# Reassigned PSUM banks and reordered prologue of the fused non-local block and attention kernel, with an earlier theta sum in the steady loop

A Trainium2 kernel in raw Bass, reviewed for correctness before it was run.

## The reference

~~~python
import numpy as np
import jax
import jax.numpy as jnp
def _softmax(x, axis=-1):
    return jax.nn.softmax(x, axis=axis)
def _gelu(x):
    return jax.nn.gelu(x, approximate=True)
def _silu(x):
    return jax.nn.silu(x)
def _sigmoid(x):
    return jax.nn.sigmoid(x)
def _layernorm(x, axis=-1, eps=1e-5):
    m = jnp.mean(x, axis=axis, keepdims=True)
    v = jnp.var(x, axis=axis, keepdims=True)
    return (x - m) / jnp.sqrt(v + eps)
def _scatter_add(tgt, idx, src, axis=0):
    return tgt.at[idx].add(src)
def _segment_sum(src, seg, n):
    return jax.ops.segment_sum(src, seg, n)
kernel_name = 'mk_conv_seq_d2_conv_nchw256_258f44'
def setup_inputs(seed: int = 0):
    np.random.seed(seed)
    _w = jnp.asarray
    def _rec_inputs():
        import jax
        import jax.numpy as jnp
        _gk = jax.random.key(seed)
        x = -0.0002928 + 1 * jax.random.normal(jax.random.fold_in(_gk, 1), (4, 256, 64, 64), jnp.float32)
        return x
    x = _rec_inputs()
    def _L0_conv_setup():
        import jax, jax.numpy as jnp
        import numpy as np
        B, C, CI, H, W = (4, 256, 128, 64, 64)
        BN_EPS = 1e-05
        key = jax.random.key(seed)
        ks = jax.random.split(key, 11)
        s_in = 1.0 / np.sqrt(C)
        s_mid = 1.0 / np.sqrt(CI)
        return {'x': jax.random.normal(ks[0], (B, C, H, W), jnp.float32), 'theta_w': jax.random.normal(ks[1], (CI, C), jnp.float32) * s_in, 'theta_b': jax.random.normal(ks[2], (CI,), jnp.float32) * s_in, 'phi_w': jax.random.normal(ks[3], (CI, C), jnp.float32) * s_in, 'phi_b': jax.random.normal(ks[4], (CI,), jnp.float32) * s_in, 'g_w': jax.random.normal(ks[5], (CI, C), jnp.float32) * s_in, 'g_b': jax.random.normal(ks[6], (CI,), jnp.float32) * s_in, 'w_w': jax.random.normal(ks[7], (C, CI), jnp.float32) * s_mid, 'w_b': jax.random.normal(ks[8], (C,), jnp.float32) * s_mid, 'gamma': jax.random.normal(ks[9], (C,), jnp.float32) * 0.1 + 1.0, 'beta': jax.random.normal(ks[10], (C,), jnp.float32) * 0.1}
    _L0_conv_all = _L0_conv_setup()
    _L0_conv_in = {k: v for k, v in _L0_conv_all.items() if k in ('theta_w', 'theta_b', 'phi_w', 'phi_b', 'g_w', 'g_b', 'w_w', 'w_b', 'gamma', 'beta', )}
    del _L0_conv_all
    def _L1_conv_setup():
        import jax, jax.numpy as jnp
        import numpy as np
        B, C, H, W = (8, 256, 64, 64)
        def conv1x1(x, w, b):
            return jnp.einsum('oc,nchw->nohw', w, x) + b[None, :, None, None]
        def maxpool2(x):
            return jax.lax.reduce_window(x, -jnp.inf, jax.lax.max, (1, 1, 2, 2), (1, 1, 2, 2), 'VALID')
        key = jax.random.key(seed)
        ks = jax.random.split(key, 10)
        d = C // 8
        dv = C // 2
        s = 0.05
        return {'x': jax.random.normal(ks[0], (B, C, H, W), jnp.float32), 'theta_w': jax.random.normal(ks[1], (d, C), jnp.float32) * s, 'theta_b': jax.random.normal(ks[2], (d,), jnp.float32) * s, 'phi_w': jax.random.normal(ks[3], (d, C), jnp.float32) * s, 'phi_b': jax.random.normal(ks[4], (d,), jnp.float32) * s, 'g_w': jax.random.normal(ks[5], (dv, C), jnp.float32) * s, 'g_b': jax.random.normal(ks[6], (dv,), jnp.float32) * s, 'out_w': jax.random.normal(ks[7], (C, dv), jnp.float32) * s, 'out_b': jax.random.normal(ks[8], (C,), jnp.float32) * s, 'gamma': jnp.array([0.3], jnp.float32)}
    _L1_conv_all = _L1_conv_setup()
    _L1_conv_in = {k: v for k, v in _L1_conv_all.items() if k in ('theta_w', 'theta_b', 'phi_w', 'phi_b', 'g_w', 'g_b', 'out_w', 'out_b', 'gamma', )}
    del _L1_conv_all
    return {
        "x": x,
        "L0_conv_theta_w": _L0_conv_in["theta_w"],
        "L0_conv_theta_b": _L0_conv_in["theta_b"],
        "L0_conv_phi_w": _L0_conv_in["phi_w"],
        "L0_conv_phi_b": _L0_conv_in["phi_b"],
        "L0_conv_g_w": _L0_conv_in["g_w"],
        "L0_conv_g_b": _L0_conv_in["g_b"],
        "L0_conv_w_w": _L0_conv_in["w_w"],
        "L0_conv_w_b": _L0_conv_in["w_b"],
        "L0_conv_gamma": _L0_conv_in["gamma"],
        "L0_conv_beta": _L0_conv_in["beta"],
        "L1_conv_theta_w": _L1_conv_in["theta_w"],
        "L1_conv_theta_b": _L1_conv_in["theta_b"],
        "L1_conv_phi_w": _L1_conv_in["phi_w"],
        "L1_conv_phi_b": _L1_conv_in["phi_b"],
        "L1_conv_g_w": _L1_conv_in["g_w"],
        "L1_conv_g_b": _L1_conv_in["g_b"],
        "L1_conv_out_w": _L1_conv_in["out_w"],
        "L1_conv_out_b": _L1_conv_in["out_b"],
        "L1_conv_gamma": _L1_conv_in["gamma"],
    }
def reference(x, L0_conv_theta_w, L0_conv_theta_b, L0_conv_phi_w, L0_conv_phi_b, L0_conv_g_w, L0_conv_g_b, L0_conv_w_w, L0_conv_w_b, L0_conv_gamma, L0_conv_beta, L1_conv_theta_w, L1_conv_theta_b, L1_conv_phi_w, L1_conv_phi_b, L1_conv_g_w, L1_conv_g_b, L1_conv_out_w, L1_conv_out_b, L1_conv_gamma):
    import jax
    import jax.numpy as jnp
    def _L0_conv_ref(x, theta_w, theta_b, phi_w, phi_b, g_w, g_b, w_w, w_b, gamma, beta):
        import jax, jax.numpy as jnp
        import numpy as np
        B, C, CI, H, W = (4, 256, 128, 64, 64)
        BN_EPS = 1e-05
        b, c, h, w = x.shape
        n = h * w
        xf = x.reshape(b, c, n)
        theta_x = jnp.einsum('ic,bcn->bni', theta_w, xf) + theta_b
        phi_x = jnp.einsum('ic,bcn->bin', phi_w, xf) + phi_b[None, :, None]
        g_x = jnp.einsum('ic,bcn->bni', g_w, xf) + g_b
        f = jnp.einsum('bni,bim->bnm', theta_x, phi_x) / n
        y = jnp.einsum('bnm,bmi->bni', f, g_x)
        y = y.transpose(0, 2, 1).reshape(b, theta_w.shape[0], h, w)
        wy = jnp.einsum('ci,bihw->bchw', w_w, y) + w_b[None, :, None, None]
        mean = jnp.mean(wy, axis=(0, 2, 3), keepdims=True)
        var = jnp.var(wy, axis=(0, 2, 3), keepdims=True)
        wy_bn = (wy - mean) * jax.lax.rsqrt(var + BN_EPS)
        wy_bn = wy_bn * gamma[None, :, None, None] + beta[None, :, None, None]
        return wy_bn + x
    def _L1_conv_ref(x, theta_w, theta_b, phi_w, phi_b, g_w, g_b, out_w, out_b, gamma):
        import jax, jax.numpy as jnp
        import numpy as np
        B, C, H, W = (8, 256, 64, 64)
        def conv1x1(x, w, b):
            return jnp.einsum('oc,nchw->nohw', w, x) + b[None, :, None, None]
        def maxpool2(x):
            return jax.lax.reduce_window(x, -jnp.inf, jax.lax.max, (1, 1, 2, 2), (1, 1, 2, 2), 'VALID')
        n, c, h, w = x.shape
        N, M = (h * w, h // 2 * (w // 2))
        theta = conv1x1(x, theta_w, theta_b).reshape(n, c // 8, N).transpose(0, 2, 1)
        phi = maxpool2(conv1x1(x, phi_w, phi_b)).reshape(n, c // 8, M)
        energy = jnp.einsum('nid,ndj->nij', theta, phi)
        attention = jax.nn.softmax(energy, axis=-1)
        g = maxpool2(conv1x1(x, g_w, g_b)).reshape(n, c // 2, M)
        out = jnp.einsum('ncj,nij->nci', g, attention)
        out = out.reshape(n, c // 2, h, w)
        out = conv1x1(out, out_w, out_b)
        return gamma * out + x
    def _gn(v, G=32, eps=1e-5):
        B_, C_, H_, W_ = v.shape
        g = v.reshape(B_, G, C_ // G, H_, W_)
        m = jnp.mean(g, axis=(2, 3, 4), keepdims=True)
        s = jnp.var(g, axis=(2, 3, 4), keepdims=True)
        return ((g - m) / jnp.sqrt(s + eps)).reshape(v.shape)
    def _ln_c(v, eps=1e-6):
        m = jnp.mean(v, axis=1, keepdims=True)
        s = jnp.var(v, axis=1, keepdims=True)
        return (v - m) / jnp.sqrt(s + eps)
    def _ln_t(v, eps=1e-5):
        m = jnp.mean(v, axis=-1, keepdims=True)
        s = jnp.var(v, axis=-1, keepdims=True)
        return (v - m) / jnp.sqrt(s + eps)
    def _to_tokens(v):
        B_, C_, H_, W_ = v.shape
        return v.reshape(B_, C_, H_ * W_).transpose(0, 2, 1)
    def _from_tokens(t, like):
        B_, C_, H_, W_ = like.shape
        return t.transpose(0, 2, 1).reshape(B_, C_, H_, W_)
    x = _L0_conv_ref(x, L0_conv_theta_w, L0_conv_theta_b, L0_conv_phi_w, L0_conv_phi_b, L0_conv_g_w, L0_conv_g_b, L0_conv_w_w, L0_conv_w_b, L0_conv_gamma, L0_conv_beta)
    x = _L1_conv_ref(x, L1_conv_theta_w, L1_conv_theta_b, L1_conv_phi_w, L1_conv_phi_b, L1_conv_g_w, L1_conv_g_b, L1_conv_out_w, L1_conv_out_b, L1_conv_gamma)
    return x
_drawn_inputs = setup_inputs
def setup_inputs(seed=0):
    import zlib
    import numpy as np
    out = dict(_drawn_inputs(seed))
    spreads = {}
    factors = {'L0_conv_theta_b': 6.361,
     'L0_conv_w_b': 8.0,
     'L1_conv_theta_b': 8.0,
     'L1_conv_phi_b': 8.0,
     'L1_conv_g_b': 8.0,
     'L1_conv_out_b': 5.643}
    for name, (base, spread) in spreads.items():
        noise = np.random.default_rng([zlib.crc32(name.encode()), seed]).standard_normal(out[name].shape)
        drawn = base * np.exp(spread * noise) if base else spread * noise
        out[name] = jnp.asarray(drawn.astype(out[name].dtype))
    for name, factor in factors.items():
        out[name] = (out[name] * factor).astype(out[name].dtype)
    return out
~~~

## The kernel before

This version passed the check below.

Parts that the change does not touch are left out, as marked.

~~~python
from contextlib import ExitStack
import concourse.bass as bass
from concourse import mybir
F32 = mybir.dt.float32
F32R = mybir.dt.float32r
ALU = mybir.AluOpType
ACT = mybir.ActivationFunctionType
AX = mybir.AxisListType
P = 128
B, C, HW = 4, 256, 4096
W_IMG = 64
KT = C // P
CH = 512
NC = HW // CH
NP = B * NC
TL = CH // P
J = HW // 4
JC = J // P
D = C // 8
DV = C // 2
W1 = 2 * D + DV
PCH = CH // 4
NS = NP * TL
LEAD = 11
AHEAD = 2 * TL
LAG = 2
BN_EPS = 1e-5
EXP_LN_SET = 6
XRING = 8
XTR = 4
XSR = LEAD + 2
GPRING = 4
# ... lines 33 to 37 left out
O_WPG, O_WT, O_WTT, O_WWT, O_WW, O_EW, O_WO, O_BGB, O_END = \
    [O_CST + o for o in (0, 512, 768, 1024, 1280, 1536, 2432, 2688, 2816)]
O_V, O_SU, O_SW, O_JUNK = 0, 1040, 1488, 1744
EW = C + W1
XG = C + DV
W_XH, W_XL, W_GH, W_GL, W_TA, W_TB, W_SET = 0, KT * C, 2 * KT * C, 2 * KT * C + KT * DV, 2 * KT * XG, 2 * KT * XG + KT * P, 2 * KT * XG + 2 * KT * P
W_X = W_GH
S_M, S_TB, S_Q, S_CW, S_WB, S_CB, S_MU, S_DEV, S_VAR, S_S, S_D, S_FB, S_BT, S_BG, S_GB, S_RT, S_AM, S_ONE, S_W = \
    0, 8, 16, 24, 40, 48, 56, 58, 66, 68, 70, 78, 86, 90, 94, 96, 98, 106, 107
V_BT, V_WB, V_GAM, V_BETA, V_BO, V_BTP, V_BG, V_G, V_BP, V_W = 0, 1, 3, 5, 7, 9, 10, 11, 12, 13
STAGES = 7
def nonlocal_then_attention(nc, xT_in, x, wpgT, wt, wtT, wwT, ww, ew, woT, bgB, cols, eye, out):
    with ExitStack() as ctx:
        def sb(name, shape, dt=F32):
            return ctx.enter_context(nc.sbuf_tensor(name, shape, dt))
        def sem(name):
            return ctx.enter_context(nc.semaphore(name))
        with nc.sbuf_tensor("first", [P, XSR * 2 * KT * CH], F32) as first:
            pass
        with nc.sbuf_tensor("first_r", [P, XSR * 2 * KT * CH], F32R) as first_r:
# ... lines 58 to 94 left out
        psum = ctx.enter_context(nc.psum_tensor("psum", [P, 8, 512], F32))
        B_E2, B_E1, B_O, B_TG, B_Y = 0, 2, 4, 5, 6
        scr_theta = nc.dram_tensor("scr_theta", [NP, 2 * D, CH], F32)
        scr_phi = nc.dram_tensor("scr_phi", [B, 2, D, J], F32)
        scr_shift = nc.dram_tensor("scr_shift", [NP, 2 * TL, P], F32)
        scr_w = nc.dram_tensor("scr_w", [2, P, W_SET], F32)
# ... lines 101 to 175 left out
        def mid(off, n):
            return first[:, off:off + n]
        def cst(off, n):
            return first[:, off:off + n]
        def kk(ap):
            return ap.rearrange("p (k n) -> p k n", k=KT)
        wpg_s, wtT_s, ww_s, ew_s = kk(cst(O_WPG, 512)), kk(cst(O_WTT, 256)), kk(cst(O_WW, 256)), kk(cst(O_EW, KT * EW))
        wt_s, wwT_s, wo_s, bgB_s = cst(O_WT, 256), cst(O_WWT, 256), cst(O_WO, 256), cst(O_BGB, P)
# ... lines 184 to 186 left out
        def v_s(b):
            return ef[:, O_V + 260 * b:O_V + 260 * b + C + 2]
        def acc(b):
            return mid(O_ACC + 1024 * (b % 2), 1024).rearrange("p (t c) -> p t c", t=TL)
        dacc_s = mid(O_DACC, 1024).rearrange("p (t c) -> p t c", t=TL)
        def s1_s(b):
            return mid(O_S1 + 512 * (b % 2), 512)
        def hl_s(b):
            return mid(O_HL + 512 * (b % 2), 512)
        def t32(b):
            return mid(O_T32 + KT * EW * (b % 2), KT * EW)
        def xT(n):
            return xT_half[n % XTR // 2][:, n % 2]
        def smc(off, n=1, parts=P):
            return sm[0:parts, off:off + n]
        def wmid(b, off, n):
            if b < 2:
                return wset[:, b, off:off + n]
            return ptf[:, (b - 2) * W_SET + off:(b - 2) * W_SET + off + n]
        const_loads = ((ident[:], eye), (vc[:], cols), (cst(O_WPG, 512), wpgT), (cst(O_WTT, 256), wtT), (cst(O_BGB, P), bgB),
                       (cst(O_WT, 256), wt), (cst(O_WWT, 256), wwT), (cst(O_WW, 256), ww), (cst(O_EW, KT * EW), ew),
                       (cst(O_WO, 256), woT))
        N_CONST = len(const_loads)
        POOL_CHUNKS = (0, 1, 3, 4, 6, 7)
        DVE_CHUNKS = (2, 5)
        def theta_bank(p):
            return B_TG if p >= LEAD else B_E2 + p % 2
        def g_bank(p):
            return B_TG if p >= LEAD else B_Y + p % 2
        def early(p):
            first = NC + 1
            each = AHEAD // (LEAD - first)
            return range(each * (p - first), each * (p - first + 1)) if p >= first else range(0)
        block = ctx.enter_context(nc.Block())
        @block.sync
        def _(sp):
            for n in range(NP):
                b, c = divmod(n, NC)
                if n >= XRING:
                    m = n - XRING
                    sp.wait_ge(tr_lo, m + 1)
                    if c in POOL_CHUNKS:
                        sp.wait_ge(acc_done, NC * (m // NC) + c + 1)
                    else:
                        sp.wait_ge(dacc, m // NC + 1)
                sp.dma_start(xt_in[:, n % XRING], xT_v[b, c]).then_inc(xin[n % XRING], 16)
                if n >= 2 and n - 2 < N_CONST:
                    sp.dma_start(*const_loads[n - 2]).then_inc(consts, 16)
            def load_x(p):
# ... lines 236 to 238 left out
                sp.dma_start(xstage[:, p % 2], x_v[b, :, :, c * CH:(c + 1) * CH]).then_inc(xst[p % 2], 16)
            def save_tp(p):
                b, c = divmod(p, NC)
                sp.wait_ge(th_lo, p + 1)
# ... lines 243 to 247 left out
            def load_theta(m):
                if m >= TH4:
                    sp.wait_ge(e2_mm, TL * (m - TH4 + 1))
                sp.wait_ge(tp_saved, 64 * (m + 1))
                sp.dma_start(theta4[0:2 * D, m % TH4].bitcast(F32), scr_theta[m]).then_inc(th4[m % TH4], 16)
                sp.dma_start(theta4[2 * D:3 * D, m % TH4].bitcast(F32), scr_theta[m, 0:D]).then_inc(th4[m % TH4], 16)
            def load_phi(b):
                sp.wait_ge(tp_saved, 64 * NC * (b + 1))
                if b >= 2:
                    sp.wait_ge(e2_mm, TL * NC * (b - 1))
                for q in range(3):
                    sp.dma_start(phi4[D * q:D * (q + 1), b % 2].bitcast(F32), scr_phi[b, q // 2]).then_inc(ph4, 16)
            def row_shift(m):
                sp.wait_ge(sh_ev, m + 1)
                sp.dma_start(scr_shift[m], shiftT[:]).then_inc(sh_saved, 16)
                sp.wait_ge(sh_saved, 16 * (m + 1))
                sp.dma_start(theta4[3 * D:3 * D + 2, m % TH4].bitcast(F32),
                             scr_shift[m].rearrange("(h r) n -> h (r n)", h=2)).then_inc(sh_row[m % TH4], 16)
            load_x(0)
            load_x(1)
            for p in range(LEAD):
                load_x(p + 2)
                if p == LEAD - 1:
                    row_shift(0)
                save_tp(p)
                if p == NC - 1:
                    load_phi(0)
                    for m in range(3):
                        load_theta(m)
                if p == 5:
                    sp.wait_ge(w_lo, B)
                    sp.dma_start(scr_w.rearrange("a p n -> p a n"),
                                 ptf[:, 0:2 * W_SET].bitcast(F32).rearrange("p (a n) -> p a n", a=2)).then_inc(w_saved, 16)
            for t in range(NP + 2):
                p = t + LEAD
                if t >= 2:
                    b, c = divmod(t - 2, NC)
                    sp.wait_ge(y_ev, KT * (t - 1))
                    sp.dma_start(out_v[b, :, :, c * CH:(c + 1) * CH], ostage[:]).then_inc(stored, 16)
                if p + 2 < NP:
                    load_x(p + 2)
                if t + 3 < NP:
                    load_theta(t + 3)
                for b in (2, 3):
                    if t == (0 if b == 2 else NC * (b - 1) - LEAD + 1):
                        sp.wait_ge(w_saved, 16)
                        sp.wait_ge(g_mm, NC * (b - 1))
# ... lines 295 to 298 left out
                if t + 1 < NP:
                    row_shift(t + 1)
                if 1 <= t and p - 1 < NP:
                    save_tp(p - 1)
                if t + 3 < NP and (t + 3) % NC == 0:
                    load_phi((t + 3) // NC)
            sp.wait_ge(stored, 16 * NP)
        @block.gpsimd
        def _(pool):
# ... lines 308 to 311 left out
            for n in range(NP):
                b, c = divmod(n, NC)
                if c == 1:
# ... lines 315 to 318 left out
                    nc.gpsimd.tensor_tensor(acc(b), xt_in[:, (n - 1) % XRING], xt_in[:, n % XRING], ALU.add).then_inc(acc_done, 2)
                elif c in POOL_CHUNKS and c > 1:
                    pool.wait_ge(xin[n % XRING], 16 * (n // XRING + 1))
                    pool.wait_ge(acc_done, NC * b + (2 if c == 3 else c if c != 6 else 5))
                    nc.gpsimd.tensor_tensor(acc(b), acc(b), xt_in[:, n % XRING], ALU.add).then_inc(acc_done, 2 if c - 1 in DVE_CHUNKS else 1)
            def split_hi(p):
                pool.wait_ge(xst[p % 2], 16 * (p // 2 + 1))
# ... lines 326 to 328 left out
            def split_lo(p):
                pool.wait_ge(xs_hi, p + 1)
                pool.wait_ge(xs_lo, p)
                nc.gpsimd.tensor_tensor(xs[:, p % XSR, 1], xstage[:, p % 2], xs[:, p % XSR, 0], ALU.subtract).then_inc(xs_lo, 1)
            def theta_hi(p):
                pool.wait_ge(th_sum, p + 1)
                pool.wait_ge(tp_saved, 64 * p)
                nc.gpsimd.tensor_scalar(tph[0:D], tp[0:D], 1.0, 1.0, ALU.mult, ALU.mult).then_inc(th_hi, 1)
            def theta_lo(p):
                pool.wait_ge(th_hi, p + 1)
                nc.gpsimd.tensor_tensor(tpl[0:D], tp[0:D], tph[0:D], ALU.subtract).then_inc(th_lo, 1)
            def bias_g(p):
                pool.wait_ge(g_raw, p + 1)
                if p >= GPRING:
                    pool.wait_ge(gt_mm, p - GPRING + 1)
                b = p // NC
                nc.gpsimd.tensor_scalar(gpool[:, p % GPRING], graw[:], smc(S_BG + b), 0.0, ALU.add, ALU.add).then_inc(g_bias, 1)
            def probs_hi(s):
                pool.wait_ge(ex2, s + 1)
# ... lines 348 to 371 left out
        def _(act):
# ... lines 373 to 400 left out
            def y_out(t, m):
                b = t // NC
                act.wait_ge(y_mm, KT * t + m + 1)
                if m == 0 and t >= 1:
                    act.wait_ge(stored, 16 * t)
                nc.scalar.activation(ostage[:, m], psum[:, B_Y + m], ACT.Identity,
                                     bias=smc(S_FB + 2 * b + m)).then_inc(y_ev, 1)
            def theta_out(p):
                b = p // NC
                act.wait_ge(th_mm, p + 1)
                if p >= 1:
                    act.wait_ge(th_lo, p)
                    act.wait_ge(phi_pool, p)
                else:
                    act.wait_ge(bias_ev, 1)
                nc.scalar.activation(tp[:], psum[0:2 * D, theta_bank(p)], ACT.Identity,
                                     bias=smc(S_BT + b, 1, 2 * D)).then_inc(th_half, 1)
            def weight_hi(b):
                act.wait_ge(w_sum, b + 1)
                nc.scalar.copy(kk(wmid(b, W_TA, KT * P))[:, :, 0:2 * D], kk(t32(b))[:, :, XG:EW])
                nc.scalar.copy(kk(wmid(b, W_GH, KT * DV)), kk(t32(b))[:, :, C:XG])
                nc.scalar.copy(kk(wmid(b, W_XH, KT * C)), kk(t32(b))[:, :, 0:C]).then_inc(w_hi, 1)
            def exponent1(e):
                m, r = divmod(e, TL)
                act.wait_ge(mx, e + 1)
                if r == 0 and m >= 2:
                    act.wait_ge(ln_done, m - 1)
                nc.scalar.activation(psum[:, B_E1:B_E1 + 2], psum[:, B_E1:B_E1 + 2], ACT.Exp, bias=nmax[:, m % 2, r:r + 1],
                                     accum_out=den[:, m % 2, r:r + 1]).then_inc(ex1, 1)
                if r == TL - 1:
                    act.wait_ge(ex1, e + 1)
                    if m >= 1:
                        act.wait_ge(sh_all, m)
                    nc.scalar.activation(lnden[:], den[:, m % 2], ACT.Ln).then_inc(ln_done, 1)
            def exponent2(s):
                act.wait_ge(e2_mm, s + 1)
                if s >= 2:
                    act.wait_ge(pt_lo, s - 1)
                nc.scalar.activation(expT[:, s % 2], psum[:, B_E2:B_E2 + 2], ACT.Exp).then_inc(ex2, 1)
            def attn_hi(t):
                act.wait_ge(pv_mm, TL * (t + 1))
                if t >= 1:
                    act.wait_ge(y_mm, KT * t)
                nc.scalar.copy(oh[:], psum[:, B_O]).then_inc(o_hi, 1)
            act.wait_ge(variance, 1)
            nc.scalar.activation(smc(S_RT, 2), smc(S_VAR, 2), ACT.Sqrt).then_inc(root, 1)
            nc.scalar.add_instruction(mybir.InstLoadActFuncSet(name=nc.get_next_instruction_name(), act_func_set_id=EXP_LN_SET))
            split_hi(0)
            weight_hi(0)
            split_hi(1)
            for p in range(LEAD):
                if 1 <= p < B:
                    weight_hi(p)
                theta_out(p)
                theta_hi(p)
                if p + 2 < LEAD:
                    split_hi(p + 2)
                for e in early(p):
                    if e < AHEAD - 1:
                        exponent1(e)
            for s in range(NS + LAG + 4):
                t, q = divmod(s, TL)
                p = t + LEAD
                if s < NS:
                    exponent2(s)
                if s + AHEAD - 1 < NS:
                    exponent1(s + AHEAD - 1)
                if q == 0 and 2 <= t <= NP + 1:
                    y_out(t - 2, 1)
# ... lines 470 to 473 left out
                if q == 3 and 1 <= t <= NP:
                    y_out(t - 1, 0)
        @block.tensor
        def _(pe):
            def split_product(o, wh, wl, vh, vl, start, stop):
                nc.tensor.matmul(o, wh, vh, start=start, stop=False)
                nc.tensor.matmul(o, wl, vh, start=False, stop=False)
                return nc.tensor.matmul(o, wh, vl, start=False, stop=stop)
            def gram(n):
                b, c = divmod(n, NC)
# ... lines 484 to 486 left out
                for t in range(TL):
                    for m in range(KT):
                        ins = nc.tensor.matmul(psum[:, 4 + 2 * (b % 2) + m], xT(n)[:, t, 0, m * P:(m + 1) * P],
                                               xT(n)[:, t], start=(c == 0 and t == 0), stop=(c == NC - 1 and t == TL - 1))
                ins.then_inc(gram_mm, 1)
            def image_product(b, stage):
                i = STAGES * b + stage
                o, o2 = psum[:, 2 * (i % 2)], psum[:, 2 * (i % 2) + 1]
                if i == 0:
                    pe.wait_ge(consts, 16 * N_CONST)
                    pe.wait_ge(ones_set, 1)
                else:
                    pe.wait_ge(mid_ev, i)
                if stage == 0:
                    pe.wait_ge(tsum, b + 1)
                    pe.wait_ge(gram_ev, b + 1)
                    for k in range(KT):
                        nc.tensor.matmul(o[:, k:k + 1], tsum_s[:, k * P:(k + 1) * P], smc(S_ONE), start=True, stop=True)
                    hl = kk(hl_s(b))
                    for m in range(KT):
                        for k in range(KT):
                            ins = nc.tensor.transpose(o2[:, m * C + k * P:m * C + (k + 1) * P], hl[:, k, m * P:(m + 1) * P], ident[:])
                elif stage == 1:
                    for m in range(KT):
# ... lines 511 to 547 left out
            for m in range(KT):
                nc.tensor.transpose(psum[:, B_E1, m * P:(m + 1) * P], sw_s[:, m], ident[:])
            for m in range(KT):
                ins = nc.tensor.matmul(psum[:, B_E1, C:EW], sw_s[:, m], ew_s[:, m, C:EW], start=(m == 0), stop=(m == KT - 1))
            ins.then_inc(su_mm, 1)
            def bias_product():
                d_v = smc(S_D, 2 * B).rearrange("p (b m) -> p b m", m=2)
                for m in range(KT):
                    nc.tensor.matmul(psum[0:2 * D, B_Y, 0:B], ew_s[:, m, XG:EW], d_v[:, :, m], start=(m == 0), stop=(m == KT - 1))
                for m in range(KT):
                    ins = nc.tensor.matmul(psum[:, B_Y, B:2 * B], ew_s[:, m, C:XG], d_v[:, :, m], start=(m == 0), stop=(m == KT - 1))
                ins.then_inc(bias_mm, 1)
            def weight_product(b):
                if b == 0:
                    pe.wait_ge(su_ev, 1)
                else:
                    pe.wait_ge(w_sum, b)
                for m in range(KT):
                    ins = nc.tensor.matmul(psum[:, B_E1 + m, 0:EW], v_s(b)[:, m * P:(m + 1) * P], su_s, start=True, stop=True)
                ins.then_inc(w_mm, 1)
            def project_theta(p, shifts=0):
                b = p // NC
                pe.wait_ge(xs_lo, p + 1)
                if p % NC == 0:
                    if b < 2:
                        pe.wait_ge(w_lo, b + 1)
                    else:
                        pe.wait_ge(wp_back, 16 * (b - 1))
                if p >= LEAD:
                    pe.wait_ge(sh_ev, shifts)
                elif p >= 2:
                    pe.wait_ge(th_sum, p - 1)
                o, w, x = psum[:, theta_bank(p)], wset[:, b % 2], xs[:, p % XSR]
                for k in range(KT):
                    nc.tensor.matmul(o, w[:, W_TA + k * P:W_TA + (k + 1) * P], x[:, 0, k], start=(k == 0), stop=False)
                    ins = nc.tensor.matmul(o, w[:, W_TB + k * P:W_TB + (k + 1) * P], x[:, 1, k], start=False, stop=(k == KT - 1))
                ins.then_inc(th_mm, 1)
            def project_g(p):
                b = p // NC
                if p >= LEAD:
                    pe.wait_ge(th_sum, p + 1)
                elif p >= 2:
                    pe.wait_ge(g_raw, p - 1)
                elif p == 0:
                    pe.wait_ge(bias_ev, 1)
                o, w, x = psum[:, g_bank(p)], wset[:, b % 2], xs[:, p % XSR]
                for k in range(KT):
                    ins = split_product(o, w[:, W_GH + k * DV:W_GH + (k + 1) * DV], w[:, W_GL + k * DV:W_GL + (k + 1) * DV],
                                        x[:, 0, k], x[:, 1, k], k == 0, k == KT - 1)
                ins.then_inc(g_mm, 1)
            def turn_g(p, gs, shifts):
                pe.wait_ge(g_bias, p + 1)
                if p >= 1:
                    pe.wait_ge(gt_lo, p)
                if gs > 0:
                    pe.wait_ge(g_raw, gs)
                if shifts > 0:
                    pe.wait_ge(sh_ev, shifts)
                nc.tensor.transpose(psum[:, B_TG, 0:P], gpool[:, p % GPRING], ident[:]).then_inc(gt_mm, 1)
            def turn_shift(m, turned, gs):
                pe.wait_ge(sh_two, m + 1)
                pe.wait_ge(gt_lo, turned)
                if gs > 0:
                    pe.wait_ge(g_raw, gs)
                if m >= 1:
                    pe.wait_ge(sh_ev, m)
                nc.tensor.transpose(psum[0:2 * TL, B_TG, 0:P], shift2[:].rearrange("p h r -> p (h r)"), ident[:]).then_inc(sh_mm, 1)
            def energies1(e):
                m, r = divmod(e, TL)
                b = m // NC
                if r == 0:
                    pe.wait_ge(th4[m % TH4], 32 * (m // TH4 + 1))
                    if m % NC == 0:
                        pe.wait_ge(ph4, 48 * (b + 1))
                if e >= 1:
                    pe.wait_ge(ex1, e)
                else:
                    pe.wait_ge(w_sum, B)
                for h in range(2):
                    ins = nc.tensor.matmul(psum[:, B_E1 + h], theta4[0:3 * D, m % TH4, r * P:(r + 1) * P],
                                           phi4[0:3 * D, b % 2, h * CH:(h + 1) * CH], start=True, stop=True)
                ins.then_inc(e1_mm, 1)
            def energies2(s):
                t, q = divmod(s, TL)
                b = t // NC
                if q == 0:
                    pe.wait_ge(sh_row[t % TH4], 16 * (t // TH4 + 1))
                if s >= 1:
                    pe.wait_ge(ex2, s)
                else:
                    pe.wait_ge(one_rows, 1)
                    pe.wait_ge(th_sum, LEAD)
                for jj in range(2):
                    ins = nc.tensor.matmul(psum[:, B_E2 + jj], phi4[0:3 * D + 2, b % 2, (2 * q + jj) * P:(2 * q + jj + 1) * P],
                                           theta4[0:3 * D + 2, t % TH4], start=True, stop=True)
                ins.then_inc(e2_mm, 1)
            def attend(s):
                t, q = divmod(s, TL)
                b = t // NC
                pe.wait_ge(pt_lo, s + 1)
                if q == 0:
                    if t >= 1:
                        pe.wait_ge(o_lo, t)
                    if t % NC == 0:
                        pe.wait_ge(gt_lo, NC * (b + 1))
                for jj in range(2):
                    ins = split_product(psum[:, B_O], gT[:, b % 2, 0, 2 * q + jj], gT[:, b % 2, 1, 2 * q + jj],
                                        pT[:, s % 2, 0, jj], pT[:, s % 2, 1, jj],
                                        q == 0 and jj == 0, q == TL - 1 and jj == 1)
                ins.then_inc(pv_mm, 1)
            def x1_part(t, m):
                b = t // NC
                if t % NC == 0 and m == 0:
                    if b < 2:
                        pe.wait_ge(w_lo, b + 1)
                    else:
                        pe.wait_ge(wx_back, 16 * (b - 1))
                if t >= 1:
                    pe.wait_ge(y_ev, KT * (t - 1) + m + 1)
                elif m == 0:
                    pe.wait_ge(g_raw, LEAD)
                w, x = wset[:, b % 2], xs[:, t % XSR]
                for k in range(KT):
                    cols = slice(k * C + m * P, k * C + (m + 1) * P)
                    ins = split_product(psum[:, B_Y + m], w[:, W_XH:W_XL][:, cols], w[:, W_XL:W_GH][:, cols],
                                        x[:, 0, k], x[:, 1, k], k == 0, False)
                ins.then_inc(xp_mm, 1)
            def convolve(t, m):
                pe.wait_ge(o_lo, t + 1)
                if t == 0 and m == 0:
                    pe.wait_ge(wo_done, 1)
                split_product(psum[:, B_Y + m], woh[:, m * P:(m + 1) * P], wol[:, m * P:(m + 1) * P], oh[:], ol[:],
                              False, True).then_inc(y_mm, 1)
            weight_product(0)
            bias_product()
            for p in range(LEAD):
                project_theta(p)
                if 1 <= p < B:
                    weight_product(p)
                if p == LEAD - 1:
                    turn_shift(0, NC, 0)
                project_g(p)
                if 1 <= p <= NC:
                    turn_g(p - 1, 0, 0)
                for e in early(p):
                    energies1(e)
            for s in range(NS + LAG + 3):
                t, q = divmod(s, TL)
                p = t + LEAD
                if s < NS:
                    energies2(s)
                if q in (0, 1) and 1 <= t <= NP:
                    x1_part(t - 1, q)
                if q == 2 and p < NP:
                    project_theta(p, t + 2)
# ... lines 703 to 708 left out
                if q == 1 and t + 1 < NP:
                    turn_shift(t + 1, min(t + NC, NP), min(p, NP))
                if q == 2 and 1 <= t <= NP:
                    convolve(t - 1, 0)
                if q == 3 and p < NP:
                    project_g(p)
                if s + AHEAD < NS:
                    energies1(s + AHEAD)
        @block.vector
        def _(dve):
            tt, ts, stt, cp = nc.vector.tensor_tensor, nc.vector.tensor_scalar, nc.vector.scalar_tensor_tensor, nc.vector.tensor_copy
            steps = [0]
            def then(ins):
# ... lines 722 to 729 left out
            def pixel_sum(b):
                dve.wait_ge(acc_done, NC * (b + 1))
                then(tt(acc(b), acc(b), dacc_s, ALU.add))
                if b >= 1:
                    dve.wait_ge(mid_mm, STAGES * (b - 1) + 1)
                nc.vector.tensor_reduce(tsum_s, acc(b).rearrange("p t c -> p c t"), AX.X, ALU.add).then_inc(tsum, 1)
            def image_result(b, stage):
                i = STAGES * b + stage
# ... lines 738 to 768 left out
            for n in range(NP):
                b, c = divmod(n, NC)
                dve.wait_ge(tr_hi, n + 1)
                tt(xT(n)[:, :, 1], xt_in[:, n % XRING], xT(n)[:, :, 0], ALU.subtract).then_inc(tr_lo, 1)
                if b >= 1 and c == 0:
                    if b >= 2:
# ... lines 775 to 779 left out
                if c == DVE_CHUNKS[1]:
                    m = n - DVE_CHUNKS[1] + DVE_CHUNKS[0]
                    tt(dacc_s, xt_in[:, m % XRING], xt_in[:, n % XRING], ALU.add).then_inc(dacc, 1)
            image_result(B - 2, STAGES - 1)
            gram_sum(B - 1)
# ... lines 785 to 829 left out
            dve.wait_ge(su_mm, 1)
            cp(su_s, psum[:, B_E1, 0:EW]).then_inc(su_ev, 1)
            def weight_sum(b):
                dve.wait_ge(w_mm, b + 1)
                tt(t32(b).rearrange("p (k n) -> p k n", k=KT), psum[:, B_E1:B_E1 + 2, 0:EW], ew_s, ALU.add).then_inc(w_sum, 1)
            def weight_lo(b):
                dve.wait_ge(w_hi, b + 1)
                ta, tb = kk(wmid(b, W_TA, KT * P)), kk(wmid(b, W_TB, KT * P))
                ts(tb[:, :, 0:2 * D], kk(ident[:]), 0.0, None, ALU.mult)
                cp(tb[:, :, 2 * D:4 * D], kk(t32(b))[:, :, XG:EW])
                tt(ta[:, :, 2 * D:4 * D], kk(t32(b))[:, :, XG:EW], ta[:, :, 0:2 * D], ALU.subtract)
                tt(kk(wmid(b, W_GL, KT * DV)), kk(t32(b))[:, :, C:XG], kk(wmid(b, W_GH, KT * DV)), ALU.subtract)
                tt(kk(wmid(b, W_XL, KT * C)), kk(t32(b))[:, :, 0:C], kk(wmid(b, W_XH, KT * C)), ALU.subtract).then_inc(w_lo, 1)
            def split_x(p):
                dve.wait_ge(xs_hi, p + 1)
                tt(xs[:, p % XSR, 1], xstage[:, p % 2], xs[:, p % XSR, 0], ALU.subtract).then_inc(xs_lo, 1)
            weight_sum(0)
            weight_lo(0)
            split_x(0)
            dve.wait_ge(bias_mm, 1)
            ts(smc(S_BT, B, 2 * D), psum[0:2 * D, B_Y, 0:B], vc[0:2 * D, V_BTP:V_BTP + 1], None, ALU.add)
            ts(smc(S_BG, B), psum[:, B_Y, B:2 * B], vc[:, V_BG:V_BG + 1], None, ALU.add).then_inc(bias_ev, 1)
            then(ts(mid(O_GWO, C), wo_s, vc[:, V_G:V_G + 1], None, ALU.mult))
            then(cp(woh[:], mid(O_GWO, C)))
            tt(wol[:], mid(O_GWO, C), woh[:], ALU.subtract).then_inc(wo_done, 1)
            def theta_sum(p):
                dve.wait_ge(th_half, p + 1)
                tt(tp[:], psum[2 * D:4 * D, theta_bank(p)], tp[:], ALU.add).then_inc(th_sum, 1)
            def phi_out(p):
                dve.wait_ge(th_sum, p + 1)
                if p >= 1:
                    dve.wait_ge(tp_saved, 64 * p)
                nc.vector.tensor_reduce(phip[D:2 * D].rearrange("p (r c) -> p r c", c=W_IMG // 2),
                                        tp[D:2 * D].rearrange("p (r i c j) -> p r c i j", i=2, j=2, c=W_IMG // 2),
                                        AX.XY, ALU.max).then_inc(phi_pool, 1)
                dve.wait_ge(phi_pool, p + 1)
                cp(phh[D:2 * D], phip[D:2 * D]).then_inc(phi_hi, 1)
                dve.wait_ge(phi_hi, p + 1)
                tt(phl[D:2 * D], phip[D:2 * D], phh[D:2 * D], ALU.subtract).then_inc(phi_lo, 1)
            def pool_g(p):
                dve.wait_ge(g_mm, p + 1)
                if p >= 1:
                    dve.wait_ge(g_bias, p)
                nc.vector.tensor_reduce(graw[:].rearrange("p (r c) -> p r c", c=W_IMG // 2),
                                        psum[:, g_bank(p)].rearrange("p (r i c j) -> p r c i j", i=2, j=2, c=W_IMG // 2),
                                        AX.XY, ALU.max).then_inc(g_raw, 1)
            def split_g(p):
                b, c = divmod(p, NC)
                dve.wait_ge(gt_mm, p + 1)
                if b >= 2:
                    dve.wait_ge(pv_mm, TL * NC * (b - 1))
                cp(gT[:, b % 2, 0, c], psum[:, B_TG, 0:P]).then_inc(gt_hi, 1)
                dve.wait_ge(gt_hi, p + 1)
                tt(gT[:, b % 2, 1, c], psum[:, B_TG, 0:P], gT[:, b % 2, 0, c], ALU.subtract).then_inc(gt_lo, 1)
            def row_max(e):
                m, r = divmod(e, TL)
                dve.wait_ge(e1_mm, e + 1)
                if m >= 2 and r == 0:
                    dve.wait_ge(ex1, TL * (m - 1))
                    dve.wait_ge(sh_all, m - 1)
                nc.vector.tensor_reduce(nmax[:, m % 2, r:r + 1], psum[:, B_E1:B_E1 + 2], AX.XY, ALU.max, negate=True).then_inc(mx, 1)
            def make_shift(m):
                dve.wait_ge(ln_done, m + 1)
                tt(shift[:], nmax[:, m % 2], lnden[:], ALU.subtract).then_inc(sh_all, 1)
                dve.wait_ge(sh_all, m + 1)
                cp(shift_r[:], shift[:]).then_inc(sh_hi, 1)
                dve.wait_ge(sh_hi, m + 1)
                if m >= 1:
                    dve.wait_ge(sh_mm, m)
                cp(shift2[:, 0], shift_r[:])
                tt(shift2[:, 1], shift[:], shift_r[:], ALU.subtract).then_inc(sh_two, 1)
            def shift_out(m):
                dve.wait_ge(sh_mm, m + 1)
                if m >= 1:
                    dve.wait_ge(sh_saved, 16 * m)
                cp(shiftT[:], psum[0:2 * TL, B_TG, 0:P]).then_inc(sh_ev, 1)
            def probs_lo(s):
                dve.wait_ge(pt_hi, s + 1)
                tt(pT[:, s % 2, 1], expT[:, s % 2], pT[:, s % 2, 0], ALU.subtract).then_inc(pt_lo, 1)
            def attn_lo(t):
                dve.wait_ge(o_hi, t + 1)
                tt(ol[:], psum[:, B_O], oh[:], ALU.subtract).then_inc(o_lo, 1)
            for p in range(LEAD):
                if 1 <= p < B:
                    weight_sum(p)
                if p == LEAD - 1:
                    make_shift(0)
                theta_sum(p)
                if p == LEAD - 1:
                    shift_out(0)
                if p + 1 < LEAD:
                    split_x(p + 1)
                phi_out(p)
                if 1 <= p < B:
                    weight_lo(p)
                pool_g(p)
                if 1 <= p <= NC:
                    split_g(p - 1)
                for e in early(p):
                    if e < AHEAD - 1:
                        row_max(e)
            for s in range(NS + LAG + 2):
                t, q = divmod(s, TL)
                p = t + LEAD
                if s + AHEAD - 1 < NS:
                    row_max(s + AHEAD - 1)
                if q == 0 and 1 <= t and p - 1 < NP:
                    pool_g(p - 1)
                if 1 <= s <= NS:
                    probs_lo(s - 1)
                if q == 0 and 1 <= t and t + NC - 1 < NP:
                    split_g(t + NC - 1)
                if q == 0 and t + 1 < NP:
                    make_shift(t + 1)
                if q == 1 and t + 1 < NP:
                    shift_out(t + 1)
                if q == 1 and 1 <= t <= NP:
                    attn_lo(t - 1)
                if q == 2 and 1 <= t and p - 1 < NP:
                    phi_out(p - 1)
                if q == 3 and p < NP:
                    theta_sum(p)
def kernel(**inputs):
    import numpy as np
    import concourse.bacc as bacc
    from concourse.bass_utils import run_bass_kernel_spmd
    def a(name):
        return np.asarray(inputs[name])
    def tiles(w):
        return np.ascontiguousarray(w.reshape(KT, P, -1).transpose(1, 0, 2).reshape(P, -1))
    def col(v):
        return tiles(v.reshape(-1, 1)) if v.size == C else v.reshape(-1, 1)
    xin = a("x").reshape(B, C, HW)
    f = xin.dtype
# ... lines 964 to 985 left out
    args = [nc.dram_tensor("in_" + n, v.shape, mybir.dt.from_np(v.dtype), kind="ExternalInput").ap() for n, v in arrays.items()]
    out = nc.dram_tensor("out_y", (B, C, HW), F32, kind="ExternalOutput").ap()
    nonlocal_then_attention(nc, *args, out)
    r = run_bass_kernel_spmd(nc, [{"in_" + n: np.ascontiguousarray(v) for n, v in arrays.items()}], core_ids=[0])
    return r.results[0]["out_y"].reshape(B, C, 64, 64)
~~~

## The change

The prologue of the attention phase gets its own PSUM layout. Theta projections take banks 4 and 5, the g projection takes bank 6, and the g and first shift transposes take bank 7. Banks 0 to 3 are then free, so the first seven energy tiles can alternate between two bank pairs, letting a matmul run while the previous tile is reduced and exponentiated. Weight preparation moves later in each prologue trip, `save_tp` trails by one trip, and the steady loop issues `theta_sum` before `probs_lo` so that the g projection can start sooner.

~~~diff
--- before.py
+++ after.py
@@ -209,15 +209,18 @@
         N_CONST = len(const_loads)
         POOL_CHUNKS = (0, 1, 3, 4, 6, 7)
         DVE_CHUNKS = (2, 5)
         def theta_bank(p):
-            return B_TG if p >= LEAD else B_E2 + p % 2
+            return B_TG if p >= LEAD else B_O + p % 2
         def g_bank(p):
-            return B_TG if p >= LEAD else B_Y + p % 2
-        def early(p):
-            first = NC + 1
-            each = AHEAD // (LEAD - first)
-            return range(each * (p - first), each * (p - first + 1)) if p >= first else range(0)
+            return B_TG if p >= LEAD else B_Y
+        def turned_g(p):
+            return psum[:, B_TG if p >= NC else B_Y + 1, 0:P]
+        def turned_shift(m):
+            return psum[0:2 * TL, B_TG if m >= 1 else B_Y + 1, 0:P]
+        def energy_banks(e):
+            o = B_E2 if e < AHEAD - 1 and e % 2 == 1 else B_E1
+            return psum[:, o:o + 2]
         block = ctx.enter_context(nc.Block())
         @block.sync
         def _(sp):
             for n in range(NP):
@@ -266,19 +269,20 @@
             load_x(0)
             load_x(1)
             for p in range(LEAD):
                 load_x(p + 2)
-                if p == LEAD - 1:
-                    row_shift(0)
-                save_tp(p)
-                if p == NC - 1:
+                if p >= 1:
+                    save_tp(p - 1)
+                if p == NC:
                     load_phi(0)
                     for m in range(3):
                         load_theta(m)
-                if p == 5:
+                if p == 6:
                     sp.wait_ge(w_lo, B)
                     sp.dma_start(scr_w.rearrange("a p n -> p a n"),
                                  ptf[:, 0:2 * W_SET].bitcast(F32).rearrange("p (a n) -> p a n", a=2)).then_inc(w_saved, 16)
+            save_tp(LEAD - 1)
+            row_shift(0)
             for t in range(NP + 2):
                 p = t + LEAD
                 if t >= 2:
                     b, c = divmod(t - 2, NC)
@@ -424,9 +428,9 @@
                 m, r = divmod(e, TL)
                 act.wait_ge(mx, e + 1)
                 if r == 0 and m >= 2:
                     act.wait_ge(ln_done, m - 1)
-                nc.scalar.activation(psum[:, B_E1:B_E1 + 2], psum[:, B_E1:B_E1 + 2], ACT.Exp, bias=nmax[:, m % 2, r:r + 1],
+                nc.scalar.activation(energy_banks(e), energy_banks(e), ACT.Exp, bias=nmax[:, m % 2, r:r + 1],
                                      accum_out=den[:, m % 2, r:r + 1]).then_inc(ex1, 1)
                 if r == TL - 1:
                     act.wait_ge(ex1, e + 1)
                     if m >= 1:
@@ -448,17 +452,16 @@
             split_hi(0)
             weight_hi(0)
             split_hi(1)
             for p in range(LEAD):
-                if 1 <= p < B:
-                    weight_hi(p)
                 theta_out(p)
                 theta_hi(p)
                 if p + 2 < LEAD:
                     split_hi(p + 2)
-                for e in early(p):
-                    if e < AHEAD - 1:
-                        exponent1(e)
+                if 1 <= p < B:
+                    weight_hi(p)
+            for e in range(AHEAD - 1):
+                exponent1(e)
             for s in range(NS + LAG + 4):
                 t, q = divmod(s, TL)
                 p = t + LEAD
                 if s < NS:
@@ -585,11 +588,11 @@
             def project_g(p):
                 b = p // NC
                 if p >= LEAD:
                     pe.wait_ge(th_sum, p + 1)
-                elif p >= 2:
-                    pe.wait_ge(g_raw, p - 1)
-                elif p == 0:
+                elif p >= 1:
+                    pe.wait_ge(g_raw, p)
+                else:
                     pe.wait_ge(bias_ev, 1)
                 o, w, x = psum[:, g_bank(p)], wset[:, b % 2], xs[:, p % XSR]
                 for k in range(KT):
                     ins = split_product(o, w[:, W_GH + k * DV:W_GH + (k + 1) * DV], w[:, W_GL + k * DV:W_GL + (k + 1) * DV],
@@ -602,30 +605,32 @@
                 if gs > 0:
                     pe.wait_ge(g_raw, gs)
                 if shifts > 0:
                     pe.wait_ge(sh_ev, shifts)
-                nc.tensor.transpose(psum[:, B_TG, 0:P], gpool[:, p % GPRING], ident[:]).then_inc(gt_mm, 1)
+                nc.tensor.transpose(turned_g(p), gpool[:, p % GPRING], ident[:]).then_inc(gt_mm, 1)
             def turn_shift(m, turned, gs):
                 pe.wait_ge(sh_two, m + 1)
                 pe.wait_ge(gt_lo, turned)
                 if gs > 0:
                     pe.wait_ge(g_raw, gs)
                 if m >= 1:
                     pe.wait_ge(sh_ev, m)
-                nc.tensor.transpose(psum[0:2 * TL, B_TG, 0:P], shift2[:].rearrange("p h r -> p (h r)"), ident[:]).then_inc(sh_mm, 1)
+                nc.tensor.transpose(turned_shift(m), shift2[:].rearrange("p h r -> p (h r)"), ident[:]).then_inc(sh_mm, 1)
             def energies1(e):
                 m, r = divmod(e, TL)
                 b = m // NC
                 if r == 0:
                     pe.wait_ge(th4[m % TH4], 32 * (m // TH4 + 1))
                     if m % NC == 0:
                         pe.wait_ge(ph4, 48 * (b + 1))
-                if e >= 1:
+                if e >= AHEAD - 1:
                     pe.wait_ge(ex1, e)
+                elif e >= 2:
+                    pe.wait_ge(ex1, e - 1)
                 else:
                     pe.wait_ge(w_sum, B)
                 for h in range(2):
-                    ins = nc.tensor.matmul(psum[:, B_E1 + h], theta4[0:3 * D, m % TH4, r * P:(r + 1) * P],
+                    ins = nc.tensor.matmul(energy_banks(e)[:, h], theta4[0:3 * D, m % TH4, r * P:(r + 1) * P],
                                            phi4[0:3 * D, b % 2, h * CH:(h + 1) * CH], start=True, stop=True)
                 ins.then_inc(e1_mm, 1)
             def energies2(s):
                 t, q = divmod(s, TL)
@@ -635,9 +640,11 @@
                 if s >= 1:
                     pe.wait_ge(ex2, s)
                 else:
                     pe.wait_ge(one_rows, 1)
+                    pe.wait_ge(ex1, AHEAD - 2)
                     pe.wait_ge(th_sum, LEAD)
+                    pe.wait_ge(g_raw, LEAD)
                 for jj in range(2):
                     ins = nc.tensor.matmul(psum[:, B_E2 + jj], phi4[0:3 * D + 2, b % 2, (2 * q + jj) * P:(2 * q + jj + 1) * P],
                                            theta4[0:3 * D + 2, t % TH4], start=True, stop=True)
                 ins.then_inc(e2_mm, 1)
@@ -663,10 +670,8 @@
                     else:
                         pe.wait_ge(wx_back, 16 * (b - 1))
                 if t >= 1:
                     pe.wait_ge(y_ev, KT * (t - 1) + m + 1)
-                elif m == 0:
-                    pe.wait_ge(g_raw, LEAD)
                 w, x = wset[:, b % 2], xs[:, t % XSR]
                 for k in range(KT):
                     cols = slice(k * C + m * P, k * C + (m + 1) * P)
                     ins = split_product(psum[:, B_Y + m], w[:, W_XH:W_XL][:, cols], w[:, W_XL:W_GH][:, cols],
@@ -681,17 +686,17 @@
             weight_product(0)
             bias_product()
             for p in range(LEAD):
                 project_theta(p)
-                if 1 <= p < B:
-                    weight_product(p)
-                if p == LEAD - 1:
-                    turn_shift(0, NC, 0)
                 project_g(p)
                 if 1 <= p <= NC:
                     turn_g(p - 1, 0, 0)
-                for e in early(p):
-                    energies1(e)
+                if 1 <= p < B:
+                    weight_product(p)
+            for e in range(AHEAD):
+                energies1(e)
+                if e == TL + 2:
+                    turn_shift(0, NC, 0)
             for s in range(NS + LAG + 3):
                 t, q = divmod(s, TL)
                 p = t + LEAD
                 if s < NS:
@@ -877,18 +882,18 @@
                 b, c = divmod(p, NC)
                 dve.wait_ge(gt_mm, p + 1)
                 if b >= 2:
                     dve.wait_ge(pv_mm, TL * NC * (b - 1))
-                cp(gT[:, b % 2, 0, c], psum[:, B_TG, 0:P]).then_inc(gt_hi, 1)
+                cp(gT[:, b % 2, 0, c], turned_g(p)).then_inc(gt_hi, 1)
                 dve.wait_ge(gt_hi, p + 1)
-                tt(gT[:, b % 2, 1, c], psum[:, B_TG, 0:P], gT[:, b % 2, 0, c], ALU.subtract).then_inc(gt_lo, 1)
+                tt(gT[:, b % 2, 1, c], turned_g(p), gT[:, b % 2, 0, c], ALU.subtract).then_inc(gt_lo, 1)
             def row_max(e):
                 m, r = divmod(e, TL)
                 dve.wait_ge(e1_mm, e + 1)
                 if m >= 2 and r == 0:
                     dve.wait_ge(ex1, TL * (m - 1))
                     dve.wait_ge(sh_all, m - 1)
-                nc.vector.tensor_reduce(nmax[:, m % 2, r:r + 1], psum[:, B_E1:B_E1 + 2], AX.XY, ALU.max, negate=True).then_inc(mx, 1)
+                nc.vector.tensor_reduce(nmax[:, m % 2, r:r + 1], energy_banks(e), AX.XY, ALU.max, negate=True).then_inc(mx, 1)
             def make_shift(m):
                 dve.wait_ge(ln_done, m + 1)
                 tt(shift[:], nmax[:, m % 2], lnden[:], ALU.subtract).then_inc(sh_all, 1)
                 dve.wait_ge(sh_all, m + 1)
@@ -901,41 +906,41 @@
             def shift_out(m):
                 dve.wait_ge(sh_mm, m + 1)
                 if m >= 1:
                     dve.wait_ge(sh_saved, 16 * m)
-                cp(shiftT[:], psum[0:2 * TL, B_TG, 0:P]).then_inc(sh_ev, 1)
+                cp(shiftT[:], turned_shift(m)).then_inc(sh_ev, 1)
             def probs_lo(s):
                 dve.wait_ge(pt_hi, s + 1)
                 tt(pT[:, s % 2, 1], expT[:, s % 2], pT[:, s % 2, 0], ALU.subtract).then_inc(pt_lo, 1)
             def attn_lo(t):
                 dve.wait_ge(o_hi, t + 1)
                 tt(ol[:], psum[:, B_O], oh[:], ALU.subtract).then_inc(o_lo, 1)
             for p in range(LEAD):
-                if 1 <= p < B:
-                    weight_sum(p)
-                if p == LEAD - 1:
-                    make_shift(0)
                 theta_sum(p)
-                if p == LEAD - 1:
-                    shift_out(0)
                 if p + 1 < LEAD:
                     split_x(p + 1)
                 phi_out(p)
+                pool_g(p)
+                if 1 <= p < B:
+                    weight_sum(p)
+                if 1 <= p <= NC:
+                    split_g(p - 1)
                 if 1 <= p < B:
                     weight_lo(p)
-                pool_g(p)
-                if 1 <= p <= NC:
-                    split_g(p - 1)
-                for e in early(p):
-                    if e < AHEAD - 1:
-                        row_max(e)
+            for e in range(AHEAD - 1):
+                row_max(e)
+                if e == TL + 1:
+                    make_shift(0)
+            shift_out(0)
             for s in range(NS + LAG + 2):
                 t, q = divmod(s, TL)
                 p = t + LEAD
                 if s + AHEAD - 1 < NS:
                     row_max(s + AHEAD - 1)
                 if q == 0 and 1 <= t and p - 1 < NP:
                     pool_g(p - 1)
+                if q == 3 and p < NP:
+                    theta_sum(p)
                 if 1 <= s <= NS:
                     probs_lo(s - 1)
                 if q == 0 and 1 <= t and t + NC - 1 < NP:
                     split_g(t + NC - 1)
@@ -946,10 +951,8 @@
                 if q == 1 and 1 <= t <= NP:
                     attn_lo(t - 1)
                 if q == 2 and 1 <= t and p - 1 < NP:
                     phi_out(p - 1)
-                if q == 3 and p < NP:
-                    theta_sum(p)
 def kernel(**inputs):
     import numpy as np
     import concourse.bacc as bacc
     from concourse.bass_utils import run_bass_kernel_spmd
~~~

## The check

The check is the build for the chip, then a run in the instruction-level simulator with its race detector on. The run must end, and the outputs must be finite and agree with the reference within bounds. The ways it can end:

A. it passes
B. a data race: two accesses to the same memory (SBUF, PSUM or DRAM) that nothing orders, a PSUM bank conflict among them
C. a semaphore race: a wait that different increments can meet, or an increment or clear that is not ordered with a wait and can change what the wait sees
D. deadlock or hang: instructions wait on each other for ever, whether the build finds the cycle, the simulator stops, or the run times out
E. NaN or inf turns up in an output or on the way
F. wrong values: finite, but they differ from the reference by more than the check allows
G. a read of memory that was never written or still holds another tile's data, or an access out of bounds
H. the build refuses the kernel: no space, an operand or instruction that the hardware rules do not allow, or a check of the builder such as low-precision accumulation
I. the chip stops the program with an error

## The review, before the run

Values used: TL=4, AHEAD=8, LEAD=11, NC=8, NP=32, XSR=13.

**Banks 4 and 5 (early theta).** `project_theta(p)` for p≥2 waits `th_sum >= p-1`, which means `theta_sum(p-2)` has finished with the same bank. ACT's `theta_out(p-2)` precedes that sum through `th_half`. Their earlier gram use ended under `gram_ev`. The first later writers are `turn_shift(1)` on bank 5 and `attend(0)` on bank 4. Both follow `energies2(0)`, which waits `th_sum >= 11`. Safe.

**Bank 6 (early g, now single).** `project_g(0)` waits `bias_ev`, and p≥1 waits `g_raw >= p`, so `pool_g(p-1)` has read the bank. `x1_part(0,0)` lost its own `g_raw` wait, but `energies2(0)` now holds `pe.wait_ge(g_raw, LEAD)` earlier in PE order. Safe.

**Bank 7 (turned g and shift 0).** `turn_g(p)` waits `gt_lo >= p`, and `turn_shift(0, NC, 0)` waits `gt_lo >= 8`. The next writer is `x1_part(0,1)` at s=5. By then PE has passed `project_theta(11, 2)` with `sh_ev >= 2`, so `shift_out(0)` is done. Steady `turn_g` starts at p=8 and `turn_shift` at m=1. Both select `B_TG`, and the DVE readers use the same helpers.

**Banks 0 to 3 (energies).** e=0,2,4,6 use 2/3 and e=1,3,5 use 0/1. Tiles 0 and 1 wait `w_sum >= 4`, which clears the weight products. Tiles 2 to 6 wait `ex1 >= e-1`, so exponent e-2 has freed the same pair. Tile 7 returns to 2/3 and waits `ex1 >= 7`, covering tile 6. `energies2(0)` overwrites 0/1 after `ex1 >= 6`, covering tile 5. Reduction, in-place Exp and matmul all call `energy_banks(e)`.

**Prologue cycles.**
- `make_shift(0)` runs after `row_max(5)` and needs `ln_done` from `exponent1(3)`.
- PE issues tiles 0 to 6 before `turn_shift(0)`, so neither blocks `row_max(5)`. Tile 7 needs exponent 6, which needs `row_max(6)`; that needs only tile 6.
- `shift_out(0)`, then `row_shift(0)`, then `energies2(0)` is a straight chain.
- In trip p, `weight_product(p)` follows `turn_g(p-1)`, whose `g_bias` and `gt_lo` inputs come from DVE trip p-1. DVE then runs `weight_sum`, `split_g` and `weight_lo` in an order that PE and ACT can feed.

**Sync.** `save_tp(p-1)` follows `load_x(p+2)`. Visible consumers of save p-1 are in compute trip p, while the split needed to recycle xstage is in DVE trip p-1. `load_phi(0)` at p=8 waits 512, exactly eight saves of 64. Ten saves run inside the loop and the eleventh follows it.

**`theta_sum` moved earlier.** At s=4t+3 it precedes `probs_lo(4t+2)`. `exponent2(4t+3)` waits on DVE only for `pt_lo >= 4t+2`, produced at DVE step 4t+2, and `exponent1` needs the `row_max` already issued. The ACT lines placing `theta_out` are not shown. A placement in the next trip would already have blocked the old version on `row_max`, so no new cycle appears.

**Least trust.** The xs ring appears to overlay `first`, which also holds `t32` and `ew_s`, and those offsets are not shown. `weight_sum(3)` now follows `split_x(4)` and is no longer ordered before ACT's `split_hi(5)`. New trouble needs `ew_s` inside columns 9216 to 11263. An xt_in ring of 8192, half of the xT ring (4096) and 10112 columns of mid buffers and constants total 22400 of 26624. That suggests the constants sit at slot 8 or later, where `split_hi(8)` follows `weight_lo(3)` through `theta_out(6)`. `weight_lo` keeps its order against the splits.

**Others.** Arithmetic is unchanged, and no visible call to `early` remains. Shapes from `energy_banks(e)[:, h]` are [128,512]. `nmax`, `den` and `lnden` reuse still has its `ex1`, `ln_done` and `sh_all` waits.

Chances: A 87%, B 5%, C 1%, D 4%, E 0.5%, F 1%, G 0.5%, H 0.5%, I 0.5%.

Forecast: A.

## The result

The version passed the check.

## Which parts matter

Each of these was run through the same check:

- the change without its part at lines 589 to 624 (from `elif p >= 2:`) of the kernel before: failed with a data race ("PsumBankConflict: PSUM bank conflict (core 0): DVE READ(psum) and the earlier PE WRITE(psum) both use PSUM bank 6, partitions 0-31, and nothing orders them: the earlier instruction is PE instruction #402 and engine DVE is only synchronized with PE instructions through #396. Two engines may not access one 2048-byte PSUM bank within the same 32-partition quadrant at the same time, reads included and whether or not their bytes overlap (here partitions 0-127 on PE and 0-127 on DVE): the bank is one single-ported RAM per partition and the hardware does not ar")
- the change without its part at lines 627 to 688 (from `ins = nc.tensor.matmul(psum[:, B_E1 + h], theta4[0:3 * D, m % TH4, r *`) of the kernel before: failed with a data race ("PsumBankConflict: PSUM bank conflict (core 0): DVE READ(psum) and the earlier PE WRITE(psum) both use PSUM bank 2, partitions 0-31, and nothing orders them: the earlier instruction is PE instruction #410 and engine DVE is only synchronized with PE instructions through #408. Two engines may not access one 2048-byte PSUM bank within the same 32-partition quadrant at the same time, reads included and whether or not their bytes overlap (here partitions 0-127 on PE and 0-127 on DVE): the bank is one single-ported RAM per partition and the hardware does not ar")

## Why

**Bank 6, one bank for every early g projection.** Before, `g_bank` alternated between `B_Y` and `B_Y + 1`, so `project_g` could run one trip ahead of `pool_g`. Now it returns `B_Y` for every p below LEAD. The wait was tightened to match: `elif p >= 1:` with `pe.wait_ge(g_raw, p)`, so `pool_g(p-1)` has finished reading before `project_g(p)` writes.

The old form waits `g_raw >= p - 1` from p = 2 on and nothing at p = 1. The first run restored it, together with the old transpose targets and energy waits. It failed with a PSUM conflict on bank 6: a DVE read against PE write #402, with DVE synchronized through #396.

Suppose each matmul and transpose counts as one instruction and #396 ends `project_g(0)`. Then #397 to #400 are `project_theta(1)` and #401 to #406 are `project_g(1)`. That is the trip with no wait. The anchor at #396 is an inference.

**Weight products on banks 2 and 3.** The second run restored lines 627 to 688. By those line numbers it brings back the fixed energy bank pair, the old waits of `energies2` and `x1_part`, the `turn_shift(0, NC, 0)` inside the loop and the early `weight_product(p)` call, while the later `weight_product(p)` call added after `turn_g` stays. Each of trips 1 to 3 would then hold two products, and the second copy's `w_sum >= b` wait is already met.

On the same count, #401 and #402 are the first copy, #403 to #408 `project_g(1)`, #409 `turn_g(0)` and #410 the second copy's write to bank 2. Its counterpart would be the read in `weight_sum(1)`. The tool names exactly bank 2, #410 and #408. So, on that count, this run shows that the moved call and its removal belong together. It does not test the alternation of the energy banks.

**Energy banks 0 to 3.** Tiles 0, 2, 4 and 6 use banks 2 and 3; tiles 1, 3 and 5 use 0 and 1. `pe.wait_ge(ex1, e - 1)` means exponents 0 to e-2 are done, which frees the pair that tile e reuses. Tile 7 returns to banks 2 and 3 behind tile 6, so it needs the stricter `pe.wait_ge(ex1, e)`. Using the looser wait there would let tile 7 write over tile 6 before its Exp (not run).

`energies2(0)` writes banks 0 and 1, last used by tile 5. Its `ex1 >= AHEAD - 2` covers that. Tile 7, earlier in PE order, has already waited for `ex1 >= 7`.

**Bank 7.** `turn_shift(0, NC, 0)` waits `gt_lo >= 8`, after every early `split_g`. The next writer is `x1_part(0, 1)` at s = 5. PE has by then passed `project_theta(11, 2)` at s = 2, which waits `sh_ev >= 2`.

**Place of the first shift.** PE issues tiles 0 to 6, then `turn_shift(0, NC, 0)`. DVE runs `row_max(0)` to `row_max(5)`, then `make_shift(0)`. With `e == TL` on PE, the transpose would stand before tile 5 and wait for `sh_two`. DVE would stand at `row_max(5)`, before `make_shift(0)`, waiting for tile 5: a deadlock (not run).

**Saves.** `save_tp` trails by one trip, and `load_phi(0)` moved to p == NC. Its 64 * 8 = 512 increments come from saves 0 to 7, all issued before it.

**Not settled.** No run isolates the energy banks, the moved `theta_sum` or the Sync order. The overlap of the xs ring with buffers inside `first` and the placement of `theta_out` in the steady loop rest on lines left out. Only the full pass covers them.

## On a chip

The pass shows that the race detector found no unordered accesses in the simulated run and that the values agree within the bounds; it gives no chip timing, so the overlap sought by alternating energy banks is unmeasured, on which nothing is shown. The Trainium skill's page on ScalarE activation tables in use, "ScalarE: Activation LUTs", reports Exp errors of up to 165 ULP measured on the chip for inputs in [1,2), and nothing shown says whether the simulator reproduces that error.

## The review in hindsight

The forecast of a pass was right. The deciding step was to list, for each reassigned bank, the last reader and the next writer. For bank 6: "`project_g(0)` waits `bias_ev`, and p≥1 waits `g_raw >= p`, so `pool_g(p-1)` has read the bank." The first run supports that place, since restoring the old waits with their neighbours brought a conflict on bank 6.

The energy banks were worked through in the same way, including the special case of tile 7, and the prologue was checked for cycles with the real position of `turn_shift(0, NC, 0)`.

The place named as least trusted, the overlay of the xs ring, could not be closed from the printed lines, and the review said so. No real flaw affected the forecast. One small omission: tile 7's `ex1 >= 7` already implies the new `ex1` wait in `energies2(0)`.

## What to carry to other kernels

When a double-buffered PSUM bank becomes a single one, raise the reuse wait by one trip and check the first trips separately: here the old form had no wait at p = 1, and restoring it with its neighbours gave a conflict on that bank. The Trainium skill's page "PSUM — Partial Sum Buffer" gives the unit to check: bank and 32-partition quadrant, reads included. When a call moves within a loop, its old copy must go in the same edit; the run with lines 627 to 688 restored fits two products meeting one consumer.
